# A change to a kernel

A Trainium2 kernel in raw Bass. Each change is traced through the code before it is run; then its result is given, and at the end why.

## The inputs

From the reference program:

~~~python
kernel_name = 'mk_recurrent_d1_jaxref_r8_95ae8a'
_drawn_inputs = setup_inputs
def setup_inputs(seed: int=0):
    np.random.seed(seed)
    _w = jnp.asarray
    def _L0_attn_setup():
        import jax, jax.numpy as jnp
        import numpy as np
        D_MODEL, N_HEADS, LATENT, ROPE = (512, 128, 64, 64)
        HEAD_DIM = D_MODEL // N_HEADS
        B, S = (2, 128)
        key = jax.random.key(seed)
        ks = jax.random.split(key, 9)
        def w(k, i, o):
            return jax.random.normal(k, (i, o), dtype=jnp.float32) * (1.0 / np.sqrt(i))
        return {'x': jax.random.normal(ks[0], (B, S, D_MODEL), dtype=jnp.float32), 'Wq_down': w(ks[1], D_MODEL, LATENT), 'Wq_up': w(ks[2], LATENT, N_HEADS * HEAD_DIM), 'Wq_rope': w(ks[3], D_MODEL, N_HEADS * ROPE), 'Wkv_down': w(ks[4], D_MODEL, LATENT), 'Wk_up': w(ks[5], LATENT, N_HEADS * HEAD_DIM), 'Wv_up': w(ks[6], LATENT, N_HEADS * HEAD_DIM), 'Wk_rope': w(ks[7], D_MODEL, ROPE), 'Wo': w(ks[8], N_HEADS * HEAD_DIM, D_MODEL)}
    _L0_attn_in = _L0_attn_setup()
    def _L0_ffn_setup():
        import jax, jax.numpy as jnp
        import numpy as np
        LORA_SCALING = 1.0 / 2.0
        def _qlora_linear(x, wq, A, B):
            w = jnp.tile(wq, (1, 4))
            base = x @ w.T
            lora = x @ A.T @ B.T
            return base + lora * LORA_SCALING
        key = jax.random.key(seed)
        ks = jax.random.split(key, 10)
        d, h, r = (512, 1376, 2)
        return {'x': jax.random.normal(ks[0], (16, 1, d), dtype=jnp.float32), 'w1q': jax.random.normal(ks[1], (h, d // 4), dtype=jnp.float32) * 0.02, 'a1': jax.random.normal(ks[2], (r, d), dtype=jnp.float32) * 0.02, 'b1': jax.random.normal(ks[3], (h, r), dtype=jnp.float32) * 0.02, 'w3q': jax.random.normal(ks[4], (h, d // 4), dtype=jnp.float32) * 0.02, 'a3': jax.random.normal(ks[5], (r, d), dtype=jnp.float32) * 0.02, 'b3': jax.random.normal(ks[6], (h, r), dtype=jnp.float32) * 0.02, 'w2q': jax.random.normal(ks[7], (d, h // 4), dtype=jnp.float32) * 0.02, 'a2': jax.random.normal(ks[8], (r, h), dtype=jnp.float32) * 0.02, 'b2': jax.random.normal(ks[9], (d, r), dtype=jnp.float32) * 0.02}
    _L0_ffn_in = _L0_ffn_setup()
    _d = {'L0_attn_x': _L0_attn_in['x'], 'L0_attn_Wq_down': _L0_attn_in['Wq_down'], 'L0_attn_Wq_up': _L0_attn_in['Wq_up'], 'L0_attn_Wq_rope': _L0_attn_in['Wq_rope'], 'L0_attn_Wkv_down': _L0_attn_in['Wkv_down'], 'L0_attn_Wk_up': _L0_attn_in['Wk_up'], 'L0_attn_Wv_up': _L0_attn_in['Wv_up'], 'L0_attn_Wk_rope': _L0_attn_in['Wk_rope'], 'L0_attn_Wo': _L0_attn_in['Wo'], 'L0_ffn_w1q': _L0_ffn_in['w1q'], 'L0_ffn_a1': _L0_ffn_in['a1'], 'L0_ffn_b1': _L0_ffn_in['b1'], 'L0_ffn_w3q': _L0_ffn_in['w3q'], 'L0_ffn_a3': _L0_ffn_in['a3'], 'L0_ffn_b3': _L0_ffn_in['b3'], 'L0_ffn_w2q': _L0_ffn_in['w2q'], 'L0_ffn_a2': _L0_ffn_in['a2'], 'L0_ffn_b2': _L0_ffn_in['b2']}
    _x0 = _d['L0_attn_x']
    _d['L0_attn_x'] = jax.random.normal(jax.random.fold_in(jax.random.key(seed), 1), (8, 256, 512), dtype=_x0.dtype)
    del _x0
    return _d
def setup_inputs(seed=0):
    import zlib
    import numpy as np
    out = dict(_drawn_inputs(seed))
    spreads = {}
    factors = {}
    for name, (base, spread) in spreads.items():
        noise = np.random.default_rng([zlib.crc32(name.encode()), seed]).standard_normal(out[name].shape)
        drawn = base * np.exp(spread * noise) if base else spread * noise
        out[name] = jnp.asarray(drawn.astype(out[name].dtype))
    for name, factor in factors.items():
        out[name] = (out[name] * factor).astype(out[name].dtype)
    return out
~~~

## The kernel

This version passes the check below. Parts that the changes do not touch are left out, as marked.

~~~python
import concourse.bass as bass
from concourse import mybir
from contextlib import ExitStack
F32 = mybir.dt.float32
F32R = mybir.dt.float32r
ALU = mybir.AluOpType
ACT = mybir.ActivationFunctionType
AX = mybir.AxisListType
B, S, D = 8, 256, 512
T = B * S
H, HD, LAT, ROPE = 128, 4, 64, 64
KD = D // 128
GH = 16
G = H // GH
SH = 4
NS = GH // SH
NT = G * B
# ... lines 18 to 22 left out
CH = 512
NC = T // CH
EPS = 1e-5
def hold(eng, passed, semaphore, value):
    eng.wait_ge(semaphore, value)
    eng.sem_inc(passed, 1)
# ... lines 29 to 31 left out
def over_chunks(eng, body):
    body(0)
    with eng.Fori(1, NC) as c:
        body(c)
def over_chunks_more(eng, body):
    body(0, True)
    with eng.Fori(1, NC - 1) as c:
        body(c, True)
    body(NC - 1, False)
def load_attention(sp, o_dram, num, den, c, nd_loaded):
    for kt in range(KD):
        for n, dst in enumerate((num, den)):
            sp.dma_start(dst[:, kt, :],
                         o_dram[2 * kt:2 * kt + 2, :, bass.ds(c * CH, CH)]
                         .rearrange("g (j r) n -> (g j) r n", j=SH)[:, 16 * n:16 * n + 16, :]).then_inc(nd_loaded, 16)
def attn_ffn_layer(nc, x, wq_down, wq_up, wq_rope, wkv_down, wk_up, wv_up, wk_rope, wo,
                   w1qT, a1T, b1T, w3qT, a3T, b3T, w2qT, a2T, b2T, out):
    v_dram = nc.dram_tensor("v_scratch", [T, H * HD], F32, kind="Internal").ap()
    o_dram = nc.dram_tensor("o_scratch", [G, 128, T], F32, kind="Internal").ap()
# ... lines 51 to 53 left out
    with top:
        def sb(ctx, name, shape, dt=F32):
            return ctx.enter_context(nc.sbuf_tensor(name, shape, dt))
        def sem(name):
            return top.enter_context(nc.semaphore(name))
        xh = sb(top, "xh", [128, KD, T], F32R)
        xl = sb(top, "xl", [128, KD, T], F32R)
        passed = sem("passed")
        attn = ExitStack()
        with attn:
            cT = sb(attn, "cT", [128, T])
            krh = sb(attn, "krh", [128, T], F32R)
            krlh = sb(attn, "krlh", [128, T], F32R)
            w_stage = sb(attn, "w_stage", [128, NS, KD, SH * ROPE])
            wh = sb(attn, "wh", [128, NS, KD, SH * ROPE], F32R)
            wl = sb(attn, "wl", [128, NS, KD, SH * ROPE], F32R)
# ... lines 70 to 83 stand in the diff
        x_in = sb(ctx, "x_in", [128, T // 128, D])
        xn = sb(ctx, "xn", [128, NTL, D])
        stats = sb(ctx, "stats", [128, NTL, 6])
        mv = sb(ctx, "mv", [128, NTL, 2])
# ... lines 88 to 94 left out
        cc = sb(ctx, "cc", [128, CH])
        vs = sb(ctx, "vs", [128, NTL, H * HD])
        tp = [ctx.enter_context(nc.psum_tensor(f"tp{i}", [128, 512], F32)) for i in range(2)]
        cp = ctx.enter_context(nc.psum_tensor("cp", [128, CH], F32))
        kp = ctx.enter_context(nc.psum_tensor("kp", [128, CH], F32))
# ... lines 100 to 117 left out
        krh_done = sem("krh_done")
        krl_done = sem("krl_done")
# ... lines 120 to 122 left out
        def chunks(eng, body, loaded=None):
            body(0, True)
            if loaded is not None:
                for n in range(1, NC):
                    eng.wait_ge(loaded[n], 16)
            with eng.Fori(1, NC) as c:
                body(c, False)
        block = ctx.enter_context(nc.Block())
        @block.sync
        def _(sp):
# ... lines 133 to 142 left out
            sp.dma_start(up_all[0:64, :, 0:64], wq_up.rearrange("p (g n) -> p g n", g=G)).then_inc(up_loaded, 16)
            sp.dma_start(up_all[64:128, :, 64:128], wk_up.rearrange("p (g n) -> p g n", g=G)).then_inc(up_loaded, 16)
            for s in range(NS):
                sp.dma_start(w_stage[:, s], wq_rope[0, s].rearrange("p (k n) -> p k n", k=KD)).then_inc(w_staged[s], 16)
            def chunk(c):
                hold(sp, passed, vs_ready, (c + 1) * NTL)
                sp.dma_start(v_dram[bass.ds(c * CH, CH), :].rearrange("(n p) d -> p n d", p=128),
                             vs[:, :, :]).then_inc(v_stored, 16)
            over_chunks(sp, chunk)
# ... lines 152 to 154 left out
        def _(pool):
            nc.gpsimd.memset(ident[:, :], 0.0).then_inc(zeroed, 1)
            nc.gpsimd.memset(up_all[:, :, :], 0.0).then_inc(zeroed, 1)
            pool.wait_ge(zeroed, 2)
# ... lines 159 to 169 stand in the diff
            nc.scalar.activation(wsh[:, :, :], ws[:, :, :], ACT.Copy).then_inc(ws_hi, 1)
            def body(c, first):
                act.wait_ge(var_ready, c + 1)
                nc.scalar.activation(std[:, :], var[:, :], ACT.Sqrt).then_inc(std_ready, 1)
                for i in range(NTL):
                    act.wait_ge(transposed, c * NTL + i + 1)
                    nc.scalar.activation(xh[:, :, bass.ds(c * CH + i * 128, 128)],
                                         tp[i % 2][:, :].rearrange("p (k n) -> p k n", k=KD),
                                         ACT.Copy).then_inc(xh_done, 1)
                act.wait_ge(c_done, c + 1)
                wait(act, v_done, c * NTL)
# ... lines 181 to 186 stand in the diff
                    act.wait_ge(v_done, c * NTL + i + 1)
                    if i == 0:
                        wait(act, v_stored, 16 * c)
                    nc.scalar.activation(vs[:, i, :], vp[i % 2][:, :], ACT.Copy).then_inc(vs_ready, 1)
            chunks(act, body)
        @block.vector
        def _(dve):
            def body(c, first):
                steps = [0]
                def link(ins):
                    steps[0] += 1
                    ins.then_inc(dve_step, 1)
                    hold(dve, passed, dve_step, c * 7 + steps[0])
                for i in range(NTL):
                    last = nc.vector.bn_stats(stats[:, i, :], x_in[:, bass.ds(c * NTL + i, 1), :].rearrange("p a d -> p (a d)"))
                link(last)
                for i in range(NTL):
                    last = nc.vector.bn_aggr(mv[:, i, :], stats[:, i, :])
                link(last)
# ... lines 206 to 213 left out
                for i in range(NTL):
                    nc.vector.tensor_scalar(xn[:, i, :], x_in[:, bass.ds(c * NTL + i, 1), :].rearrange("p a d -> p (a d)"),
                                            mv[:, i, 0:1], rs[:, 3, i:i + 1], ALU.subtract, ALU.mult).then_inc(xn_ready, 1)
                for i in range(NTL):
                    dve.wait_ge(xh_done, c * NTL + i + 1)
                    xs = bass.ds(c * CH + i * 128, 128)
                    nc.vector.tensor_tensor(xl[:, :, xs], tp[i % 2][:, :].rearrange("p (k n) -> p k n", k=KD),
                                            xh[:, :, xs], ALU.subtract).then_inc(xl_done, 1)
                if first:
                    dve.wait_ge(ws_hi, 1)
                    nc.vector.tensor_tensor(wsl[:, :, :], ws[:, :, :], wsh[:, :, :], ALU.subtract).then_inc(ws_ready, 1)
                dve.wait_ge(krh_done, c + 1)
                nc.vector.tensor_tensor(krlh[0:64, bass.ds(c * CH, CH)], kp[0:64, :],
                                        krh[0:64, bass.ds(c * CH, CH)], ALU.subtract).then_inc(krl_done, 1)
            dve.wait_ge(x_loaded[0], 16)
            chunks(dve, body, x_loaded)
        @block.tensor
        def _(pe):
            pe.wait_ge(ident_ready, 1)
            pe.wait_ge(small_loaded, 80)
            def chunk(c):
                for i in range(NTL):
# ... lines 236 to 240 left out
                    for k in range(KD):
                        last = nc.tensor.transpose(tp[i % 2][:, k * 128:(k + 1) * 128],
                                                   xn[:, i, k * 128:(k + 1) * 128], ident[:, :])
                    last.then_inc(transposed, 1)
                pe.wait_ge(xl_done, (c + 1) * NTL)
                pe.wait_ge(ws_ready, 1)
                xs = bass.ds(c * CH, CH)
                wait(pe, cc_ready, c)
                for dst, lo, done in ((cp, 0, c_done), (kp, 128, kr_done)):
                    if lo:
                        wait(pe, krl_done, 2 * c)
                    for k in range(KD):
                        for n, (w, xx) in enumerate(((wsh, xh), (wsh, xl), (wsl, xh))):
                            last = nc.tensor.matmul(dst[:, :], w[:, k, lo:lo + 128], xx[:, k, xs],
                                                    start=(k == 0 and n == 0), stop=(k == KD - 1 and n == 2))
                    last.then_inc(done, 1)
                pe.wait_ge(cc_ready, c + 1)
                for i in range(NTL):
                    if i < 2:
                        wait(pe, vs_ready, c * NTL)
                    else:
                        pe.wait_ge(vs_ready, c * NTL + i - 1)
# ... lines 263 to 270 stand in the diff
        slot1 = sb(ctx, "slot1", [128, NS, SH, S], F32R)
        slot2 = sb(ctx, "slot2", [128, NS, SH, S], F32R)
        k1 = sb(ctx, "k1", [128, NS, S], F32R)
        k2 = sb(ctx, "k2", [128, NS, S], F32R)
        content = sb(ctx, "content", [128, 3, S], F32R)
# ... lines 276 to 280 left out
        mrow = sb(ctx, "mrow", [SH * 2, NS, 128], F32R)
        o_sb = sb(ctx, "o_sb", [128, S])
        st = ctx.enter_context(nc.psum_tensor("st", [128, 2, SH, S], F32))
        sx = ctx.enter_context(nc.psum_tensor("sx", [128, 2, 512], F32))
# ... lines 285 to 292 stand in the diff
        ql_done = sem("ql_done")
        s2_done = sem("s2_done")
        k_ready = sem("k_ready")
        content_done = sem("content_done")
# ... lines 297 to 312 left out
        def iterations(eng, body):
            body(0, True, False, True)
            with eng.Fori(1, NT - 1) as t:
                body(t, False, False, True)
            body(NT - 1, False, False, False)
            body(NT, False, True, False)
        block = ctx.enter_context(nc.Block())
        @block.sync
        def _(sp):
            def load_content(tt, s):
                hold(sp, passed, ct_hi, tt + 1)
                hold(sp, passed, ct_lo, 2 * (tt + 1))
                hold(sp, passed, ct_copy, tt + 1)
                sp.dma_start(k1[64:KC, s, :].bitcast(F32),
                             content[64 + 16 * s:80 + 16 * s, :, :].bitcast(F32)).then_inc(ct_in[s], 16)
                for j in range(SH):
                    r = 64 + 12 * j
                    sp.dma_start(slot1[r:r + 12, s, j, :].bitcast(F32),
                                 content[16 * s + 4 * j:16 * s + 4 * j + 4, :, :].bitcast(F32)).then_inc(ct_in[s], 16)
            def load_v(tt, par):
                g, b = tt // B, tt % B
                sp.dma_start(v_it[:, bass.ds(par, 1), :, :].rearrange("p a k n -> p (a k) n"),
                             v_dram[bass.ds(b * S, S), bass.ds(g * (GH * HD), GH * HD)]
                             .rearrange("(k p) n -> p k n", p=128)).then_inc(v_loaded, 16)
            def store_o(tt):
                hold(sp, passed, o_evac, tt + 1)
                sp.dma_start(o_dram[bass.ds(tt // B, 1), :, bass.ds((tt % B) * S, S)]
                             .rearrange("a p n -> (a p) n"), o_sb[:, :]).then_inc(o_stored, 16)
            def max_row(tt, s, v):
                hold(sp, passed, mrow_ready, v + 1)
                sp.dma_start(slot1[112:113, s, :, :].bitcast(F32),
                             mrow[:, s, :].bitcast(F32)).then_inc(mrow_in[s], 16)
            def body(t, first, stage):
                for s in range(NS):
                    u = t * NS + s
                    if not first or s >= 2:
                        max_row(t, (s + 2) % NS, u - 2)
                    if not first or s >= 3:
                        hold(sp, passed, st_done, u * 2 - 4)
                    if s < NS - 1:
                        load_content(t, s + 1)
                    else:
                        load_content(t + 1, 0)
                        hold(sp, passed, vx_ready, t * NS + 1)
                        load_v(t + 1, (t + 1) % 2)
                        if not first:
                            store_o(t - 1)
                    if stage is not None:
# ... lines 361 to 367 stand in the diff
            with sp.Fori(1, B) as b:
                body(b, False, None)
            with sp.Fori(1, G - 1) as g:
                body(g * B, False, g)
                with sp.Fori(1, B) as b:
                    body(g * B + b, False, None)
            with sp.Fori((G - 1) * B, NT - 1) as t:
                body(t, False, None)
            t = NT - 1
            for s in range(NS):
                u = t * NS + s
                max_row(t, (s + 2) % NS, u - 2)
                if s < NS - 1:
                    hold(sp, passed, st_done, u * 2 - 4)
                    load_content(t, s + 1)
                else:
                    store_o(t - 1)
            for s in range(2):
                max_row(NT, (s + 2) % NS, NT * NS + s - 2)
            store_o(NT - 1)
# ... lines 388 to 402 stand in the diff
                nc.gpsimd.tensor_copy(up[:, :], up_all[:, bass.ds(g, 1), :].rearrange("p a n -> p (a n)")).then_inc(up_ready, 1)
            def body(t, b, first, refill_g):
                if refill_g is not None:
                    hold(pool, passed, content_done, t + 1)
                    copy_up(refill_g)
                bs = bass.ds(b * S, S)
                for s in range(NS):
                    u = t * NS + s
                    if not first:
                        hold(pool, passed, st_done, u * 2 - 6)
                    nc.gpsimd.tensor_copy(k1[0:64, s, :], krh[0:64, bs]).then_inc(k_ready, 1)
                    nc.gpsimd.tensor_copy(k2[:, s, :], krlh[:, bs]).then_inc(k_ready, 1)
                    if not first:
                        hold(pool, passed, av_done, u - 3)
                    if s == 0:
                        hold(pool, passed, v_loaded, 16 * (t + 1))
                    nc.gpsimd.tensor_copy(
                        vx[:, s, :, :, 4 * s:4 * s + 4],
                        v_it[:, bass.ds(t % 2, 1)].rearrange("p a k (j r) -> p (a k) j r", j=SH)
                        [:, :, :, 4 * s:4 * s + 4]).then_inc(vx_ready, 1)
# ... lines 423 to 436 stand in the diff
                body(b, b, False, None)
            body(B - 1, B - 1, False, 1)
            with pool.Fori(1, G - 1) as g:
                with pool.Fori(0, B - 1) as b:
                    body(g * B + b, b, False, None)
                body(g * B + (B - 1), B - 1, False, g + 1)
            with pool.Fori(0, B - 1) as b:
                body(b + (G - 1) * B, b, False, None)
            t = NT - 1
            for s in range(NS):
                u = t * NS + s
                hold(pool, passed, st_done, u * 2 - 6)
                nc.gpsimd.tensor_copy(k1[0:64, s, :], krh[0:64, (B - 1) * S:B * S]).then_inc(k_ready, 1)
                nc.gpsimd.tensor_copy(k2[:, s, :], krlh[:, (B - 1) * S:B * S]).then_inc(k_ready, 1)
                hold(pool, passed, av_done, u - 3)
                if s == 0:
                    hold(pool, passed, v_loaded, 16 * (t + 1))
                nc.gpsimd.tensor_copy(
                    vx[:, s, :, :, 4 * s:4 * s + 4],
                    v_it[:, t % 2].rearrange("p k (j r) -> p k j r", j=SH)[:, :, :, 4 * s:4 * s + 4]).then_inc(vx_ready, 1)
        @block.scalar
        def _(act):
            def content_hi(tt):
# ... lines 460 to 466 stand in the diff
                    if s == NS - 1 and not first:
                        act.wait_ge(av_done, t * NS)
                        act.wait_ge(o_stored, 16 * t)
                        nc.scalar.activation(o_sb[:, :], ob[:, 0, :], ACT.Copy).then_inc(o_evac, 1)
                    for kt in range(2):
                        if has_v:
                            v = u - 3
                            act.wait_ge(st_done, 2 * v + kt + 1)
                            if kt == 0 and not (first and s == 3):
                                act.wait_ge(av_done, v)
                            nc.scalar.activation(probs[:, kt], st[:, kt], ACT.Exp, scale=SCALE).then_inc(exp_done, 1)
                        if s == NS - 1 and kt == 0 and more:
                            for n in range(NS):
                                act.wait_ge(ct_in[n], 80 * (t + 1))
                            content_hi(t + 1)
                    if not last:
                        act.wait_ge(proj_done, u + 1)
                        if not first:
                            act.wait_ge(st_done, u * 2 - 6)
# ... lines 486 to 494 stand in the diff
        @block.vector
        def _(dve):
            def content_lo(tt):
                dve.wait_ge(ct_hi, tt + 1)
                for lo, piece in ((0, 1), (64, 2)):
                    nc.vector.tensor_tensor(content[lo:lo + 64, piece, :], ob[lo:lo + 64, 1, :],
                                            content[lo:lo + 64, 0, :], ALU.subtract).then_inc(ct_lo, 1)
            def body(t, first, last, more):
                for s in range(NS if not last else 2):
                    u = t * NS + s
                    if not first or s >= 2:
                        sv = (s + 2) % NS
                        dve.wait_ge(mt_done, u - 1)
                        nc.vector.tensor_copy(mrow[:, sv, :], sx[0:SH * 2, 0, 0:128]).then_inc(mrow_ready, 1)
                    if (not first or s >= 1) and not (last and s >= 1):
                        dve.wait_ge(qh_done, 2 * u)
                        sv = (s + 3) % NS
                        nc.vector.tensor_copy(slot2[0:64, sv, :, :], slot1[0:64, sv, :, :]).then_inc(s2_done, 1)
                    if (not first or s >= 1) and not (last and s >= 1):
                        v, sv = u - 1, (s + 3) % NS
                        for j in range(SH):
                            if j == 2 and s == NS - 1 and more:
                                content_lo(t + 1)
                            dve.wait_ge(smax_done, v * SH + j + 1)
                            nc.vector.tensor_reduce(mx[:, sv, 2 * j:2 * j + 2],
                                                    sx[:, j % 2, :].rearrange("p (a k) -> p a k", a=2),
                                                    axis=AX.X, op=ALU.max).then_inc(max_done, 1)
                    if not last:
                        for e in range(2):
# ... lines 524 to 529 stand in the diff
        def _(pe):
            def content_product(tt):
                pe.wait_ge(up_ready, tt // B + 1)
                nc.tensor.matmul(ob[:, 1, :], up[:, :], cT[:, bass.ds((tt % B) * S, S)],
                                 start=True, stop=True).then_inc(content_done, 1)
            def transpose_max(s, v):
                pe.wait_ge(max_done, v * SH + SH)
                nc.tensor.transpose(sx[0:SH * 2, 0, 0:128], mx[:, s, :], ident[:, :]).then_inc(mt_done, 1)
            def scores(s, v, first, between=None):
                pe.wait_ge(ql_done, 2 * v + 2)
                pe.wait_ge(s2_done, v + 1)
                for kt in range(2):
                    ks = slice(kt * 128, kt * 128 + 128)
                    if not first:
                        pe.wait_ge(exp_done, 2 * v - 1 + kt)
                    for n, (kk, q, rows) in enumerate(((k1, slot1, KC + 1), (k2, slot2, 128))):
                        for hf in range(2):
                            last = nc.tensor.matmul(st[:, kt, 2 * hf:2 * hf + 2, :], kk[0:rows, s, ks],
                                                    q[0:rows, s, 2 * hf:2 * hf + 2, :],
                                                    start=(n == 0), stop=(n == 1))
                    last.then_inc(st_done, 1)
                    if kt == 0 and between is not None:
                        transpose_max(*between)
            def row_scores(s, v, j, first):
                if j >= 2 or not first:
                    pe.wait_ge(max_done, v * SH + j - 1)
                for qt in range(2):
                    last = nc.tensor.matmul(sx[:, j % 2, qt * S:(qt + 1) * S],
                                            slot1[0:KC, s, j, qt * 128:qt * 128 + 128], k1[0:KC, s, :],
                                            start=True, stop=True)
                last.then_inc(smax_done, 1)
            def project(t, s, bs):
                for p in range(2):
                    for k in range(KD):
                        for n, (w, xx) in enumerate(((wh, xh), (wh, xl), (wl, xh))):
                            last = nc.tensor.matmul(pj[:, p, :], w[:, s, k, 128 * p:128 * p + 128], xx[:, k, bs],
                                                    start=(k == 0 and n == 0), stop=(k == KD - 1 and n == 2))
                last.then_inc(proj_done, 1)
            def values(s, v):
                for kt in range(2):
                    for j in range(SH):
                        last = nc.tensor.matmul(ob[32 * j:32 * j + 32, 0, :], vx[:, s, kt, j, :], probs[:, kt, j, :],
                                                start=(s == 0 and kt == 0), stop=(s == NS - 1 and kt == 1),
                                                tile_position=(0, 32 * j))
                last.then_inc(av_done, 1)
            def body(t, first, last, more):
                bs = bass.ds((t % B) * S, S)
                for s in range(NS if not last else 3):
                    u = t * NS + s
                    has_v3 = not first or s >= 3
                    has_v1 = (not first or s >= 1) and not (last and s >= 1)
                    s3, s1 = (s + 1) % NS, (s + 3) % NS
                    if has_v3:
# ... lines 583 to 585 left out
                        scores(s3, v, first, ((s + 2) % NS, u - 2) if not last or s < 2 else None)
                    elif first and s == 2:
                        transpose_max(0, 0)
                    if s == NS - 1:
                        if not first:
                            pe.wait_ge(o_evac, t)
                        if more:
                            content_product(t + 1)
                    if has_v1:
                        v = u - 1
                        tv = t if s >= 1 else t - 1
                        pe.wait_ge(qh_done, 2 * v + 2)
                        pe.wait_ge(ct_in[s1], 80 * (tv + 1))
                        pe.wait_ge(k_ready, 2 * v + 2)
                        if not (first and s == 1):
                            pe.wait_ge(mrow_ready, v)
                        row_scores(s1, v, 0, first and s == 1)
                        row_scores(s1, v, 1, first and s == 1)
                    if not last:
                        pe.wait_ge(w_ready, (t // B) * NS + s + 1)
                        if not (first and s == 0):
# ... lines 607 to 611 left out
                    if has_v3:
                        v = u - 3
                        pe.wait_ge(exp_done, 2 * v + 2)
                        pe.wait_ge(vx_ready, v + 1)
# ... lines 616 to 622 stand in the diff
def finish(nc, sb, sem, passed, x_tok, xh, xl, o_dram, wo, w1qT, a1T, b1T, w3qT, a3T, b3T, w2qT, a2T, b2T, out_tok):
    ctx = ExitStack()
    with ctx:
        NR = len(FR)
# ... lines 627 to 638 left out
        num = sb(ctx, "num", [128, KD, CH])
        den = sb(ctx, "den", [128, KD, CH])
        nd_loaded = sem("nd_loaded")
        recip = sem("recip_done")
        setup_ffn(nc, sb, sem, passed, xh, xl, wo, w1qT, a1T, b1T, w3qT, a3T, b3T, w2qT, a2T, b2T,
                  w13h, w13l, w2h, w2l, woh, wol, b13, lr, sh, sl, a2, b2, o_dram, num, den, nd_loaded, recip)
        ffn_and_output(nc, sb, sem, passed, x_tok, xh, xl, o_dram, w13h, w13l, w2h, w2l, woh, wol, b13, lr, sh, sl,
                       a2, b2, num, den, nd_loaded, recip, out_tok)
def setup_ffn(nc, sb, sem, passed, xh, xl, wo, w1qT, a1T, b1T, w3qT, a3T, b3T, w2qT, a2T, b2T,
              w13h, w13l, w2h, w2l, woh, wol, b13, lr, sh, sl, a2, b2, o_dram, num, den, nd_loaded, recip):
# ... lines 649 to 651 left out
    with ctx:
# ... lines 653 to 663 left out
        sp_ = ctx.enter_context(nc.psum_tensor("sump", [128, CH], F32))
        lp = ctx.enter_context(nc.psum_tensor("lp", [96, CH], F32))
# ... lines 666 to 708 left out
        def _(pool):
# ... lines 710 to 723 left out
            nc.gpsimd.tensor_tensor(wol[:, :, :], rawo[:, :, :], woh[:, :, :], ALU.subtract).then_inc(lo, 1)
        @block.scalar
        def _(act):
            act.wait_ge(eye, 1)
            nc.scalar.activation(oner[:, :], one[:, :], ACT.Copy).then_inc(la_hi, 1)
            act.wait_ge(la_ready, 3)
            nc.scalar.activation(lah[:, :, :], la[:, :, :], ACT.Copy).then_inc(la_hi, 1)
            def b_hi_part(hf):
                act.wait_ge(loaded[4], 96 * (hf + 1))
                nc.scalar.activation(b13[:, :, hf * FH:(hf + 1) * FH], rawb[:, :, :], ACT.Copy).then_inc(b_hi, 1)
            act.wait_ge(loaded[1], 32)
            nc.scalar.activation(w13h[:, :, :], raw13[:, :, :], ACT.Copy).then_inc(hi, 1)
            def chunk(c):
                cs = bass.ds(c * CH, CH)
                act.wait_ge(sum_done, c + 1)
                nc.scalar.activation(sh[:, cs], sp_[:, :], ACT.Copy).then_inc(sh_done, 1)
                act.wait_ge(lp_done, c + 1)
                wait(act, lr_done, c)
                nc.scalar.activation(lr[0:64, cs], lp[0:64, :], ACT.Copy, scale=0.5)
                nc.scalar.activation(lrt[64:96, :], lp[64:96, :], ACT.Copy, scale=0.5).then_inc(lrh_done, 1)
# ... lines 744 to 747 left out
            nc.scalar.activation(woh[:, :, :], rawo[:, :, :], ACT.Copy).then_inc(hi, 1)
# ... lines 749 to 754 left out
        def _(dve):
            dve.wait_ge(la_hi, 2)
            nc.vector.tensor_tensor(lal[:, :, :], la[:, :, :], lah[:, :, :], ALU.subtract).then_inc(la_split, 1)
            dve.wait_ge(hi, 1)
            nc.vector.tensor_tensor(w13l[:, :, :], raw13[:, :, :], w13h[:, :, :], ALU.subtract).then_inc(lo, 1)
            def chunk(c):
                cs = bass.ds(c * CH, CH)
                dve.wait_ge(sh_done, c + 1)
                nc.vector.tensor_tensor(sl[:, cs], sp_[:, :], sh[:, cs], ALU.subtract).then_inc(sl_done, 1)
                dve.wait_ge(lrh_done, c + 1)
                nc.vector.scalar_tensor_tensor(out=lr[64:96, cs], in0=lp[64:96, :], scalar=0.5, in1=lrt[64:96, :],
                                               op0=ALU.mult, op1=ALU.subtract).then_inc(lr_done, 1)
            def b_lo_part(hf):
                dve.wait_ge(b_hi, hf + 1)
                fs = slice(hf * FH, (hf + 1) * FH)
                nc.vector.tensor_tensor(b13[32:64, :, fs], rawb[32:64, :, :], b13[32:64, :, fs],
                                        ALU.subtract).then_inc(b_lo, 1)
# ... lines 772 to 786 left out
        def _(pe):
            pe.wait_ge(la_hi, 1)
            def chunk(c, first=False):
                cs = bass.ds(c * CH, CH)
                wait(pe, sl_done, c)
                for k in range(KD):
                    for xx in (xh, xl):
                        last = nc.tensor.matmul(sp_[:, :], oner[:, :], xx[:, k, cs],
                                                start=(k == 0 and xx is xh), stop=(k == KD - 1 and xx is xl))
                last.then_inc(sum_done, 1)
                if first:
                    pe.wait_ge(la_hi, 2)
                    pe.wait_ge(la_split, 1)
                wait(pe, lr_done, c)
                for k in range(KD):
                    for n, (w, xx) in enumerate(((lah, xh), (lah, xl), (lal, xh))):
                        last = nc.tensor.matmul(lp[:, :], w[:, k, :], xx[:, k, cs],
                                                start=(k == 0 and n == 0), stop=(k == KD - 1 and n == 2))
                last.then_inc(lp_done, 1)
# ... lines 806 to 808 left out
def ffn_and_output(nc, sb, sem, passed, x_tok, xh, xl, o_dram, w13h, w13l, w2h, w2l, woh, wol, b13, lr, sh, sl,
# ... lines 810 to 814 left out
    with ctx:
# ... lines 816 to 826 left out
        zp = ctx.enter_context(nc.psum_tensor("zp", [128, CH], F32))
# ... lines 828 to 850 left out
        def _(sp):
            def chunk(c, more):
                def load_xt(i):
                    sp.dma_start(xt[:, i % 2, :], x_tok[:, bass.ds(c * NI + i, 1), :]
                                 .rearrange("p a d -> p (a d)")).then_inc(xt_loaded[i % 2], 16)
                wait(sp, res_done, c * NI)
                load_xt(0)
                load_xt(1)
                if more:
                    hold(sp, passed, ol_done, (c + 1) * KD)
                    load_attention(sp, o_dram, num, den, c + 1, nd_loaded)
                for i in range(NI):
                    hold(sp, passed, res_done, c * NI + i + 1)
                    sp.dma_start(out_tok[:, bass.ds(c * NI + i, 1), :].rearrange("p a d -> p (a d)"),
                                 res[:, i % 2, :]).then_inc(stored[i % 2], 16)
                    if i + 2 < NI:
                        load_xt(i + 2)
# ... lines 868 to 871 left out
        def _(pool):
# ... lines 873 to 875 left out
            def chunk(c, more):
                for i in range(NI):
                    if more:
                        normalise(c + 1, i)
                    hold(pool, passed, xt_loaded[i % 2], 16 * (c * (NI // 2) + i // 2 + 1))
                    hold(pool, passed, prod_done, c * NI + i + 1)
                    nc.gpsimd.tensor_tensor(res[:, i % 2, :], res[:, i % 2, :], xt[:, i % 2, :], ALU.add).then_inc(res_done, 1)
# ... lines 883 to 885 left out
        def hi_part(act, c, r):
# ... lines 887 to 890 left out
            nc.scalar.activation(hh[0:n, r, :], hsum[0:n, 1, :], ACT.Copy).then_inc(hh_done, 1)
        @block.scalar
        def _(act):
            def chunk(c):
                for m in range(MT):
                    r = m // 4
                    n = FR[r]
                    act.wait_ge(gate_done, c * MT + m + 1)
                    if m >= 2:
                        act.wait_ge(hid_done, c * MT + m - 1)
                    else:
                        wait(act, hid_done, c * MT)
                    nc.scalar.activation(gate[0:n, m % 2, :], gp[m % 2][0:n, :], ACT.Silu).then_inc(silu_done, 1)
                    if 2 <= m < 2 + KD:
                        act.wait_ge(on_done, c * KD + m - 1)
                        if m == 2:
                            wait(act, a_done, c * NI)
                        nc.scalar.activation(oh[:, m - 2, :], num[:, m - 2, :], ACT.Copy).then_inc(oh_done, 1)
                    if m % 4 == 1 and m > 4:
                        hi_part(act, c, r - 1)
                hi_part(act, c, NR - 1)
                act.wait_ge(zmm_done, (c + 1) * NR)
                nc.scalar.activation(z[:, :], zp[:, :], ACT.Copy, scale=0.5).then_inc(z_ready, 1)
                for i in range(NI):
                    act.wait_ge(y_done, c * NI + i + 1)
                    if i >= 2:
                        act.wait_ge(prod_done, c * NI + i - 1)
                    else:
                        wait(act, prod_done, c * NI)
                    nc.scalar.activation(gt[:, i % 2, :], yp[i % 2][:, :], ACT.Silu).then_inc(g_done, 1)
            over_chunks(act, chunk)
        @block.vector
        def _(dve):
            def chunk(c, more):
                for m in range(MT):
# ... lines 926 to 942 left out
                    if j == 3:
                        dve.wait_ge(hh_done, c * NR + r + 1)
                        nc.vector.tensor_tensor(hl[0:n, r, :], hsum[0:n, 1, :], hh[0:n, r, :],
                                                ALU.subtract).then_inc(hl_done, 1)
                    if 3 <= m < 3 + KD:
                        dve.wait_ge(oh_done, c * KD + m - 2)
                        nc.vector.tensor_tensor(ol[:, m - 3, :], num[:, m - 3, :], oh[:, m - 3, :],
                                                ALU.subtract).then_inc(ol_done, 1)
# ... lines 951 to 965 left out
        def _(pe):
            def chunk(c):
                cs = bass.ds(c * CH, CH)
                def low_rank(r):
# ... lines 970 to 973 left out
                    for j in range(4):
                        last = nc.tensor.matmul(zp[32 * j:32 * j + 32, :], a2[0:n, r, j, :], hid[0:n, r % 2, j, :],
                                                start=(r == 0), stop=(r == NR - 1), tile_position=(0, 32 * j))
                    last.then_inc(zmm_done, 1)
                def attn_out(i):
# ... lines 979 to 982 left out
                    for k in range(KD):
                        for n, (o, w) in enumerate(((oh, woh), (oh, wol), (ol, woh))):
                            last = nc.tensor.matmul(ap[i % 2][:, :], o[:, k, i * 128:(i + 1) * 128], w[:, k, :],
                                                    start=(k == 0 and n == 0), stop=(k == KD - 1 and n == 2))
                    last.then_inc(a_done, 1)
# ... lines 988 to 1055 left out
~~~

## The check

Each version is built for the chip and then run in the instruction-level simulator with its race detector on. The run must end, and the outputs must be finite and agree with the reference within bounds. A version can fail by a data race, a semaphore race, a deadlock, NaN or inf, wrong values, a read of memory that it has not written, or a refusal by the build. The simulator fills memory that was never written with NaN and refuses most reads of bytes that still belong to an earlier tile.

## Change 1, to the kernel above

~~~diff
--- before.py
+++ after.py
@@ -70,14 +70,16 @@
             up_all = sb(attn, "up_all", [128, G, 128])
             ident = sb(attn, "ident", [128, 128])
             w_staged = [sem(f"w_staged{s}") for s in range(NS)]
+            w_hi = sem("w_hi")
+            w_ready = sem("w_ready")
             project_inputs(nc, sb, sem, passed, x_tok, wq_down, wkv_down, wk_rope, wv_up, wq_up, wk_up, v_dram,
-                           xh, xl, cT, krh, krlh, up_all, ident, w_stage, wq_rope, w_staged)
-            attention(nc, sb, sem, passed, xh, xl, cT, krh, krlh, w_stage, wh, wl, wq_rope, w_staged, up_all,
-                      ident, v_dram, o_dram)
+                           xh, xl, cT, krh, krlh, up_all, ident, w_stage, wh, wl, wq_rope, w_staged, w_hi, w_ready)
+            attention(nc, sb, sem, passed, xh, xl, cT, krh, krlh, w_stage, wh, wl, wq_rope, w_staged, w_hi,
+                      w_ready, up_all, ident, v_dram, o_dram)
         finish(nc, sb, sem, passed, x_tok, xh, xl, o_dram, wo, w1qT, a1T, b1T, w3qT, a3T, b3T, w2qT, a2T, b2T,
                out_tok)
 def project_inputs(nc, sb, sem, passed, x_tok, wq_down, wkv_down, wk_rope, wv_up, wq_up, wk_up, v_dram,
-                   xh, xl, cT, krh, krlh, up_all, ident, w_stage, wq_rope, w_staged):
+                   xh, xl, cT, krh, krlh, up_all, ident, w_stage, wh, wl, wq_rope, w_staged, w_hi, w_ready):
     NTL = CH // 128
     ctx = ExitStack()
     with ctx:
@@ -159,11 +161,11 @@
             nc.gpsimd.affine_select(out=ident[:, :], in_=ident[:, :], compare_op=ALU.not_equal, fill=1.0,
                                     base=0, pattern=[[-1, 128]], channel_multiplier=1).then_inc(ident_ready, 1)
             pool.wait_ge(ident_ready, 1)
-            def chunk(c):
-                hold(pool, passed, krh_done, c + 1)
-                nc.gpsimd.tensor_copy(krlh[64:128, bass.ds(c * CH, CH)],
-                                      krh[64:128, bass.ds(c * CH, CH)]).then_inc(krl_done, 1)
-            over_chunks(pool, chunk)
+            for s in range(NS):
+                pool.wait_ge(w_staged[s], 16)
+                nc.gpsimd.tensor_copy(wh[:, s], w_stage[:, s]).then_inc(w_hi, 1)
+                pool.wait_ge(w_hi, s + 1)
+                nc.gpsimd.tensor_tensor(wl[:, s], w_stage[:, s], wh[:, s], ALU.subtract).then_inc(w_ready, 1)
         @block.scalar
         def _(act):
             act.wait_ge(small_loaded, 80)
@@ -181,6 +183,7 @@
                 nc.scalar.activation(cc[:, :], cp[:, :], ACT.Copy).then_inc(cc_ready, 1)
                 act.wait_ge(kr_done, c + 1)
                 nc.scalar.activation(krh[:, bass.ds(c * CH, CH)], kp[:, :], ACT.Copy).then_inc(krh_done, 1)
+                nc.scalar.activation(krlh[64:128, bass.ds(c * CH, CH)], kp[64:128, :], ACT.Copy).then_inc(krl_done, 1)
                 act.wait_ge(cc_ready, c + 1)
                 nc.scalar.activation(cT[:, bass.ds(c * CH, CH)], cc[:, :], ACT.Copy)
                 for i in range(NTL):
@@ -263,8 +266,8 @@
                     nc.tensor.matmul(vp[i % 2][:, :], cc[64:128, i * 128:(i + 1) * 128], wv[64:128, :],
                                      start=True, stop=True).then_inc(v_done, 1)
             over_chunks(pe, chunk)
-def attention(nc, sb, sem, passed, xh, xl, cT, krh, krlh, w_stage, wh, wl, wq_rope, w_staged, up_all, ident,
-              v_dram, o_dram):
+def attention(nc, sb, sem, passed, xh, xl, cT, krh, krlh, w_stage, wh, wl, wq_rope, w_staged, w_hi, w_ready,
+              up_all, ident, v_dram, o_dram):
     KC = 64 + 3 * HD * SH
     ctx = ExitStack()
     with ctx:
@@ -285,8 +288,7 @@
         pj = ctx.enter_context(nc.psum_tensor("pj", [128, 2, S], F32))
         ob = ctx.enter_context(nc.psum_tensor("ob", [128, 2, S], F32))
         init_done = sem("init_done")
-        w_hi = sem("w_hi")
-        w_ready = sem("w_ready")
+        slot_zeroed = sem("slot_zeroed")
         up_ready = sem("up_ready")
         proj_done = sem("proj_done")
         qh_done = sem("qh_done")
@@ -361,7 +363,8 @@
                         hold(sp, passed, w_ready, stage * NS + s + 1)
                         sp.dma_start(w_stage[:, s], wq_rope[bass.ds(stage + 1, 1), s].rearrange("a p (k n) -> (a p) k n", k=KD)).then_inc(w_staged[s], 16)
             sp.sem_inc(o_stored, 16)
-            sp.wait_ge(init_done, 3)
+            sp.wait_ge(init_done, 6)
+            sp.wait_ge(slot_zeroed, 1)
             load_v(0, 0)
             load_content(0, 0)
             body(0, True, 0)
@@ -388,15 +391,12 @@
             sp.wait_ge(o_stored, 16 * (NT + 1))
         @block.gpsimd
         def _(pool):
-            nc.gpsimd.memset(slot1[:, :, :, :].bitcast(F32), 0.0).then_inc(init_done, 1)
             nc.gpsimd.memset(k1[:, :, :].bitcast(F32), -1.0).then_inc(init_done, 1)
             nc.gpsimd.memset(vx[:, :, :, :, :], 0.0).then_inc(init_done, 1)
-            pool.wait_ge(init_done, 3)
+            pool.wait_ge(init_done, 2)
             for s in range(NS):
                 nc.gpsimd.memset(vx[:, s, :, :, 16 + 4 * s:20 + 4 * s], 1.0).then_inc(init_done, 1)
             def refill(g, s):
-                hold(pool, passed, w_staged[s], 16 * (g + 1))
-                nc.gpsimd.tensor_copy(wh[:, s], w_stage[:, s]).then_inc(w_hi, 1)
                 hold(pool, passed, w_hi, g * NS + s + 1)
                 nc.gpsimd.tensor_tensor(wl[:, s], w_stage[:, s], wh[:, s], ALU.subtract).then_inc(w_ready, 1)
             def copy_up(g):
@@ -423,14 +423,11 @@
                     if s == NS - 1:
                         content_copies(t + 1)
                     if refill_g is not None:
-                        hold(pool, passed, qh_done, 2 * u + 2)
                         refill(refill_g, s)
             def content_copies(tt):
                 hold(pool, passed, ct_hi, tt + 1)
                 nc.gpsimd.tensor_copy(content[0:64, 2, :], content[0:64, 0, :]).then_inc(ct_copy, 1)
             copy_up(0)
-            for s in range(NS):
-                refill(0, s)
             content_copies(0)
             body(0, 0, True, None)
             with pool.Fori(1, B - 1) as b:
@@ -460,7 +457,7 @@
                 act.wait_ge(content_done, tt + 1)
                 nc.scalar.activation(content[64:128, 1, :], ob[64:128, 1, :], ACT.Copy)
                 nc.scalar.activation(content[:, 0, :], ob[:, 1, :], ACT.Copy).then_inc(ct_hi, 1)
-            def body(t, first, last, more):
+            def body(t, first, last, more, refill_g):
                 for s in range(NS if not last else 3):
                     u = t * NS + s
                     has_v = not first or s >= 3
@@ -486,9 +483,24 @@
                         for e in range(2):
                             nc.scalar.activation(slot1[0:64, s, e:SH:2, :], pj[64 * e:64 * e + 64, :, :],
                                                  ACT.Copy).then_inc(qh_done, 1)
-            act.wait_ge(init_done, 3)
+                    if refill_g is not None:
+                        act.wait_ge(w_staged[s], 16 * (refill_g + 1))
+                        nc.scalar.activation(wh[:, s], w_stage[:, s], ACT.Copy).then_inc(w_hi, 1)
             content_hi(0)
-            iterations(act, body)
+            act.wait_ge(init_done, 6)
+            act.wait_ge(slot_zeroed, 1)
+            body(0, True, False, True, None)
+            with act.Fori(1, B - 1) as b:
+                body(b, False, False, True, None)
+            body(B - 1, False, False, True, 1)
+            with act.Fori(1, G - 1) as g:
+                with act.Fori(0, B - 1) as b:
+                    body(g * B + b, False, False, True, None)
+                body(g * B + (B - 1), False, False, True, g + 1)
+            with act.Fori(0, B - 1) as b:
+                body(b + (G - 1) * B, False, False, True, None)
+            body(NT - 1, False, False, False, None)
+            body(NT, False, True, False, None)
             act.wait_ge(av_done, NT * NS)
             act.wait_ge(o_stored, 16 * NT)
             nc.scalar.activation(o_sb[:, :], ob[:, 0, :], ACT.Copy).then_inc(o_evac, 1)
@@ -524,6 +536,7 @@
                             dve.wait_ge(qh_done, 2 * u + e + 1)
                             nc.vector.tensor_tensor(slot2[64:128, s, e:SH:2, :], pj[64 * e:64 * e + 64, :, :],
                                                     slot1[0:64, s, e:SH:2, :], ALU.subtract).then_inc(ql_done, 1)
+            nc.vector.memset(slot1[:, :, :, :].bitcast(F32), 0.0).then_inc(slot_zeroed, 1)
             content_lo(0)
             iterations(dve, body)
         @block.tensor
@@ -616,7 +629,8 @@
                         if s == NS - 1 and more:
                             pe.wait_ge(ct_lo, 2 * (t + 2))
                         values(s3, v)
-            pe.wait_ge(init_done, 7)
+            pe.wait_ge(init_done, 6)
+            pe.wait_ge(slot_zeroed, 1)
             content_product(0)
             pe.wait_ge(ct_lo, 2)
             iterations(pe, body)
~~~

### Trace

1. The diff, hunk by hunk.
 - Top level: `w_hi` and `w_ready` are created before `project_inputs`; `wh`, `wl` and both semaphores are passed to both functions.
 - Projection, pool: the `krlh[64:128]` copy loop goes; four copies to `wh` and four subtractions to `wl` come in.
 - Projection, act: a new copy `kp[64:128]` to `krlh[64:128]`, with `krl_done`.
 - Attention semaphores: `slot_zeroed` is new.
 - sp start: `init_done` 3 becomes 6, plus `slot_zeroed`.
 - pool start: the `slot1` memset goes; the inner wait 3 becomes 2; `refill` loses its `w_staged` wait and its `wh` copy.
 - pool body: the `qh_done` hold goes, as do the four `refill(0, s)` calls.
 - act: `body` gains `refill_g` with the `wh` copy; its loops are split; `content_hi(0)` moves ahead of the init wait.
 - dve: memset of `slot1`. pe: waits 6 and `slot_zeroed`.

2. Arguments. The call ends `up_all, ident, w_stage, wh, wl, wq_rope, w_staged, w_hi, w_ready`, as does the signature. The attention call and signature both run `krh, krlh, w_stage, wh, wl, wq_rope, w_staged, w_hi, w_ready, up_all, ident`. They match. `sem` always enters `top`, so moving two names adds nothing; one semaphore is new in total. SBUF does not grow.

3. `krlh[64:128]` values. Before, it was a copy of `krh[64:128]`, itself an F32R copy of `kp[64:128]`. Now it is an F32R activation Copy of the same `kp` rows. Same rounding, same value. Start partitions are 64 in and 64 out, and ScalarE may read PSUM. Legal.

4. Can act and dve collide on `kp`? After `krh_done` reaches c+1, dve reads `kp[0:64]` while act reads `kp[64:128]`. `kp` is [128, 512] F32, one bank. The Trainium skill's PSUM page says that collisions go by bank and 32-partition quadrant, and that accesses in different quadrants of a bank run clean. dve uses quadrants 0 and 1, act quadrants 2 and 3. The preceding full-width act read of `kp` precedes dve through `dve.wait_ge(krh_done, c + 1)`. No collision.

5. Can pe overwrite `kp` early? pe runs `wait(pe, krl_done, 2 * c)` before chunk c's `kp` group. Increments per chunk: one from act (new), one from dve.
 - c=1: the wait is 2. act's second increment needs `kr_done` 2, which pe raises only after this wait, and dve's second needs `krh_done` 2, which needs the same. So 2 means one from each.
 - c=2: 4 means two from each. c=3: 6, likewise.
 The full-width `kp` read is covered too, since dve waited on `krh_done`. No ambiguous wait. The writes to `krlh[0:64]` and `krlh[64:128]` are disjoint. The attention block reads `krlh` after the block boundary, as it reads `cT`, whose act write carries no semaphore at all.

6. First `wh`/`wl` fill. sp issues `w_stage[:, s]` with `w_staged[s]` +16. pool: `pool.wait_ge(w_staged[s], 16)`, copy to `wh` (w_hi s+1), `pool.wait_ge(w_hi, s + 1)`, subtract to `wl` (w_ready s+1). The wait between the two pool operations is there. Nobody else touches these buffers in this block. At the end `w_hi` = 4 and `w_ready` = 4. This pool code depends only on DMAs, so it cannot block.

7. Counts later. The refill for g=1 runs at t=7. act waits for `w_staged[s]` >= 32: 16 from the first block and 16 from sp at stage 0 (t=0). Then act raises `w_hi` to 5, 6, 7, 8 for s=0..3. pool's `hold(pool, passed, w_hi, g * NS + s + 1)` asks for 5..8. `w_ready` becomes 5..8. pe at t=8 asks for `(t // B) * NS + s + 1` = 5..8. Last refill, g=7 at t=55: act asks for 128; sp's stages 0..6 add 7*16 to the first 16, which is 128. `w_hi` reaches 32 and pool asks for 29..32. All agree.

8. Is `wh[:, s]` overwritten while pe reads it? The last reader of the old group is project(7, s). act's new copy comes after `act.wait_ge(proj_done, u + 1)` in the same trip, with u=28+s, and the increment sits on the last matmul of both halves. The tensor page says that matmuls complete in order. Closed. For `wl`, pool's hold on `qh_done` is gone; its hold on `w_hi` follows act's copy, which follows `proj_done`. Closed.

9. Is `w_stage` overwritten early? At t=8, s, sp waits for `w_ready` >= 4+s+1, raised after pool's subtraction, which follows act's copy through `w_hi`. At t=0, `w_ready` is already 4 and the readers finished in the previous block. The same chain orders each new `w_staged` increment after act's wait. pool's read of DMA-written `w_stage` is ordered through act's wait and `w_hi`. Closed.

10. Deadlock round t=7. pool at s waits for act's `w_hi` at that u, after issuing the k copies and `vx` of u. act there needs `proj_done` u+1 and `st_done` up to 2(u-3)+2. pe at step u needs `k_ready` 2u, from pool's step u-1, placed before pool's refill of u-1. Its `vx_ready` u-2 is older. At s=3 pool runs `content_copies(8)` before the refill and needs `ct_hi` 9, which act raises in `content_hi(8)` at kt=0, before its own refill. act needs `ct_in[n]` 640, loaded by sp by t=7, s=2. sp at t=8 needs `w_ready` 5 and up, from pool's t=7. `copy_up` waits for `content_done` 8, which pe raised at t=6. No cycle.

11. act's trips. t=0; 1..6; 7 with refill 1; for g=1..6, 8g..8g+6 and then 8g+7 with refill g+1; 56..62; 63 with `more` False; 64 with `last`. That is 0..64, each once, with the flags `iterations` gave. The refill is absent whenever `last` is set. pool already runs nested loops with the same index forms.

12. Init counts. pool: k1 and vx give 2, four memsets of ones give 6. `pool.wait_ge(init_done, 2)` precedes the ones that overlap the zeroed `vx`. sp, act and pe wait for 6, the new total; a leftover 7 would have hung, and pe's line is changed.

13. Who touches `slot1` before the dve memset? sp writes slot rows only after `sp.wait_ge(slot_zeroed, 1)`. act writes `slot1[0:64]` in `body`, after its own `slot_zeroed` wait. pe waits too. dve's reads wait for `qh_done`, raised after act's wait, so the memset is finished. Every byte is still zeroed, [128, 4, 4, 256], under the same F32 view.

14. `content_hi(0)` before the init waits. It writes only `content`, which no memset touches, and waits for `content_done` 1. pe raises that after `init_done` 6, `slot_zeroed` 1 and `up_ready` 1. The dve memset precedes `content_lo(0)` and waits for nothing; pool's memsets and `copy_up(0)` wait for no act work. The start cannot lock.

15. Weighing. No fault was found. The riskiest new access is act's copy into `wh[:, s]` during the last iteration of a group, closed by `act.wait_ge(proj_done, u + 1)`; next is the shared `kp` bank, closed by disjoint quadrants. Some semaphore names stand in left-out lines, but no printed waiter depends on a removed increment. The version is expected to pass.

Verdict before the run: it passes the check (chance of passing: 93 in 100).

### Result

The version passed the check.

## Why change 1 passed

A near version failed with a semaphore race:

~~~text
SemaphoreRace: Pool (I-1365) waits for semaphore $132 init_done >= 2, which can be met by Pool (I-1362) (incremented it to 1), Pool (I-1363) (incremented it to 2) and also by Pool (I-1362) (incremented it to 1), DVE (I-2541) (incremented it to 3): on hardware the wait may pass after either.
~~~

From that version to this one:

~~~diff
--- before.py
+++ after.py
@@ -289,4 +289,5 @@
         ob = ctx.enter_context(nc.psum_tensor("ob", [128, 2, S], F32))
         init_done = sem("init_done")
+        slot_zeroed = sem("slot_zeroed")
         up_ready = sem("up_ready")
         proj_done = sem("proj_done")
@@ -363,5 +364,6 @@
                         sp.dma_start(w_stage[:, s], wq_rope[bass.ds(stage + 1, 1), s].rearrange("a p (k n) -> (a p) k n", k=KD)).then_inc(w_staged[s], 16)
             sp.sem_inc(o_stored, 16)
-            sp.wait_ge(init_done, 7)
+            sp.wait_ge(init_done, 6)
+            sp.wait_ge(slot_zeroed, 1)
             load_v(0, 0)
             load_content(0, 0)
@@ -486,5 +488,6 @@
                         nc.scalar.activation(wh[:, s], w_stage[:, s], ACT.Copy).then_inc(w_hi, 1)
             content_hi(0)
-            act.wait_ge(init_done, 7)
+            act.wait_ge(init_done, 6)
+            act.wait_ge(slot_zeroed, 1)
             body(0, True, False, True, None)
             with act.Fori(1, B - 1) as b:
@@ -534,5 +537,5 @@
                             nc.vector.tensor_tensor(slot2[64:128, s, e:SH:2, :], pj[64 * e:64 * e + 64, :, :],
                                                     slot1[0:64, s, e:SH:2, :], ALU.subtract).then_inc(ql_done, 1)
-            nc.vector.memset(slot1[:, :, :, :].bitcast(F32), 0.0).then_inc(init_done, 1)
+            nc.vector.memset(slot1[:, :, :, :].bitcast(F32), 0.0).then_inc(slot_zeroed, 1)
             content_lo(0)
             iterations(dve, body)
@@ -627,5 +630,6 @@
                             pe.wait_ge(ct_lo, 2 * (t + 2))
                         values(s3, v)
-            pe.wait_ge(init_done, 7)
+            pe.wait_ge(init_done, 6)
+            pe.wait_ge(slot_zeroed, 1)
             content_product(0)
             pe.wait_ge(ct_lo, 2)
~~~

The place most easily broken is `pool.wait_ge(init_done, 2)`. It must mean that both Pool memsets, of `k1` and of `vx`, are finished, because the memsets of 1.0 that follow write inside `vx`. In this version only Pool increments `init_done` in the printed lines: 2 from those memsets, then 4 more, so waits for 6 name the full set. The wait for 2 has one possible set, since the later four increments come behind it.

What keeps it so is the DVE line `nc.vector.memset(slot1[:, :, :, :].bitcast(F32), 0.0).then_inc(slot_zeroed, 1)`, with separate `slot_zeroed` waits on sp, act and pe. The near version put that increment on `init_done`. Its message names both sets for the value 2: Pool I-1362 with Pool I-1363, or Pool I-1362 with DVE I-2541. The second leaves I-1363, likely the `vx` memset, unproven. The deciding rule comes from the message: a wait must not be satisfiable by an increment that it did not count, unless that increment is ordered after the wait or after the increments that it counted.

In the kernel before the change all three memsets were Pool's and the wait was for 3, every increment issued before it, so one set could meet it. What the near version would do on a chip was not run.

The trace in hindsight. The forecast was right. Step 12 carries the case: 2 + 4 = 6 increments and the wait for 2 before the overlapping memsets. It counts them but never says that DVE must not share `init_done`, which is the risk that the near version met. Step 13 covers the `slot_zeroed` waits that replace it. Steps 5 and 7 recount correctly: `krl_done` 2 per chunk, `w_staged` 16 + 7*16 = 128, `w_hi` 32. The pass settles in the simulator the doubts of steps 4, 10 and 14 about the shared `kp` bank and the waits round t=7 and the start; for the chip, step 4 rests on the quadrant rule of the PSUM page. Step 15 admits left-out lines, but the counts do not rest on them.

To carry over. When an initialising memset moves to another engine, check each low-count wait on the shared semaphore: if the moved increment can stand in for one that the wait needs, separate the two, for example by giving it its own semaphore as here, and make every later reader or writer of that memory come behind the memset, as here by a wait on that semaphore, directly or through another engine's later signal.
